# A change to a kernel

A Trainium2 kernel in raw Bass for eight cores. Each change is traced through the code before it is run; then its result is given, and at the end why.

## The inputs

From the reference program:

~~~python
kernel_name = 'mk_prb_d1_jaxref_r4_0fa56d'
~~~

The reference program's inputs, by name, type and shape, before any split over the cores:

~~~text
L0_attn_hidden_states: float32 [1, 2048, 512]
L0_attn_Wq: float32 [512, 512]
L0_attn_Wk: float32 [512, 512]
L0_attn_Wv: float32 [512, 512]
L0_attn_Wo: float32 [512, 512]
L0_attn_Wg1: float32 [16, 512]
L0_attn_Wg2: float32 [512, 16]
L0_attn_o_norm_weight: float32 [16]
L0_ffn_A: float32 [8, 64, 512]
L0_ffn_B: float32 [8, 512, 64]
L0_ffn_Wr: float32 [8, 512]
L0_ffn_br: float32 [8]
~~~

## The kernel

This version passes the check below. Parts that the changes do not touch are left out, as marked.

~~~python
from contextlib import ExitStack
import numpy as np
import concourse.bass as bass
from concourse import mybir
CORES = 8
P = 128
S = 2048
D = 512
NH = 32
HD = 16
HH = HD // 2
CH = 64
NCH = S // CH
# ... lines 14 to 16 left out
KT = D // P
ST = S // P
BW = 512
NB = S // BW
NQ = S // CORES
QT = NQ // P
VW = HD + 1
# ... lines 24 to 33 left out
HIT = 2.0e38
# ... lines 35 to 42 left out
Q_AT = {"C": 0, "D": CH, "B": 2 * CH, "A": 3 * CH}
KEYS = {"A": (192, 512), "B": (128, 1024), "C": (64, 1536), "D": (0, 2048)}
RUN0 = [("B", i) for i in range(2)] + [("C", i) for i in range(3)]
RUN1 = [("A", 0)] + [("D", i) for i in range(4)]
NP_ = len(RUN0)
assert all(KEYS[q][1] == BW * sum(1 for r in RUN0 + RUN1 if r[0] == q) for q in "ABCD")
# ... lines 49 to 63 left out
for _g, _banks in enumerate(GROUPS):
    for _b, _tiles in enumerate(_banks):
        _at = _b * BW
# ... lines 67 to 69 left out
        assert _at <= (_b + 1) * BW and (_at == (_b + 1) * BW or _b == len(_banks) - 1)
# ... lines 71 to 79 left out
UNITS = [(1, g, n) for n in range(NB - 1) for g in range(2)] + [(1, 0, NB - 1), (0, 0, 0), (1, 1, NB - 1), (0, 1, 0)]
# ... lines 81 to 92 left out
def unit_width(u):
    return BW if UNITS[u][0] else NQ
# ... lines 95 to 128 left out
def build(nc, x, xt, xq, wqkv, wlr, wg2, wo, wa, wb, onorm, br, rope, ropeq, krows, cbias, fut, perm, identf, identb, tri,
# ... lines 130 to 133 left out
    xr = x.rearrange("(n p) d -> p n d", p=P)
    xqr = xq.rearrange("(n p) d -> p n d", p=P)
    outr = out.rearrange("(n p) d -> p n d", p=P)
    with ExitStack() as ctx:
        def sb(name, shape, dt):
            return ctx.enter_context(nc.sbuf_tensor(name, shape, dt))
        def sem(name):
            return ctx.enter_context(nc.semaphore(name))
        ps = ctx.enter_context(nc.psum_tensor("ps", [P, 8, BW], F32))
        ARENA = 15750
        arena = sb("arena", [P, ARENA], F32)
        place = {"A": 0, "B": 0}
        def carve(stage, words):
            at = place[stage]
            place[stage] = at + words
            assert place[stage] <= ARENA, (stage, place)
            return arena[:, at:at + words]
        xh = sb("xh", [P, 2, KT, BW], F32R)
        xl = sb("xl", [P, 2, KT, BW], F32R)
        wh = sb("wh", [P, 2, KT, D], F32R)
        wl = sb("wl", [P, 2, KT, D], F32R)
        xnq = sb("xnq", [P, KT, NQ], F32)
        idf = sb("idf", [P, P], F32)
        idb = sb("idb", [P, P], BF16)
        tri_sb = sb("tri_sb", [P, CH], BF16)
        own_sb = sb("own_sb", [P, 2, P], BF16)
        cbias_sb = sb("cbias_sb", [P, QT, NCH], F32)
        fut_sb = sb("fut_sb", [P, QT, NCH], BF16)
        pick_sb = sb("pick_sb", [P, QT, NP_], F32)
        lr = sb("lr", [P, NQ], F32)
        vall = sb("vall", [P, NH * ST * VW], F32)
        v4 = vall[:].rearrange("p (h t w) -> p h t w", h=NH, t=ST)
        kstack = sb("kstack", [P, RING, S], BF16)
        qstack = sb("qstack", [P, NH, NQ], BF16)
        mstack = sb("mstack", [P, NH, NCH], BF16)
        maskq = sb("maskq", [P, NH, QT, NCH], BF16)
# ... lines 170 to 175 stand in the diff
        wa_sb = wq_sb
        rot = carve("A", 8 * BW).rearrange("p (s k c) -> p s k c", s=4, k=2)
        cs = carve("A", 4 * BW).rearrange("p (s k c) -> p s k c", s=2, k=2)
        csq = carve("A", 2 * NQ).rearrange("p (k c) -> p k c", k=2)
        parts = carve("A", 4 * NPART * BW).bitcast(BF16).rearrange("p (s k a c) -> p s k a c", s=4, k=2, a=NPART)
        wlr_sb = carve("A", KT * 24).rearrange("p (k n) -> p k n", k=KT)
        stats = carve("A", 4 * 6).rearrange("p (t k) -> p t k", t=4)
        mv = carve("A", 4 * 2).rearrange("p (t k) -> p t k", t=4)
        rstd = carve("A", NB * 4).rearrange("p (n t) -> p n t", n=NB)
        LP = NE + 7
        lg = carve("A", QT * LP).rearrange("p (t e) -> p t e", t=QT)
        lghit = carve("A", QT * LP).rearrange("p (t e) -> p t e", t=QT)
        lmax8 = carve("A", QT * 8).rearrange("p (t e) -> p t e", t=QT)
        lexp = carve("A", QT * NE).rearrange("p (t e) -> p t e", t=QT)
        lsum = carve("A", QT)
        br_sb = carve("A", NE)
        wg2_sb = carve("A", D)
        ew = sb("ew", [P, QT, NE], F32)
        ksum = sb("ksum", [P, 4, NCH], F32)
        kmT = cs[:, 0].rearrange("p k c -> p (k c)")[:, 0:4 * P]
        kmean = sb("kmean", [P, 4, NCH], F32)
        kmp = sb("kmp", [P, 4, NPART, NCH], BF16)
        perm_sb = sb("perm_sb", [P, NCH], F32)
        PROBS = 3
        prob = carve("B", PROBS * 2 * BW).rearrange("p (s c) -> p s c", s=PROBS)
        stage = carve("B", 2 * HB * NQ).rearrange("p (s c) -> p s c", s=2 * HB)
        sq_first = carve("B", KT * NQ)
        hw = sq_first.rearrange("p (t n) -> p t n", t=QT)
        assert place["B"] == KT * D + 4 * 2 * BW
        sig = carve("B", KT * NQ).rearrange("p (k c) -> p k c", k=KT)
        merged = carve("B", 2 * NQ).rearrange("p (s c) -> p s c", s=2)
        GW = NCH + TOPK
        gate = carve("B", HB * QT * GW).rearrange("p (h t c) -> p h t c", h=HB, t=QT)
        ghit = carve("B", HB * QT * GW).rearrange("p (h t c) -> p h t c", h=HB, t=QT)
        top8 = carve("B", HB * QT * 8).rearrange("p (h t c) -> p h t c", h=HB, t=QT)
        mxp = carve("B", 2 * NP_).rearrange("p (s k) -> p s k", s=2)
        mxs = carve("B", QT * NP_).rearrange("p (t k) -> p t k", t=QT)
        sel_sb = carve("B", 2 * 32).rearrange("p (s k) -> p s k", s=2)
        means_sb = carve("B", 2 * 32).rearrange("p (s k) -> p s k", s=2)
        onorm_sb = carve("B", 2)
        scratch = carve("B", 1)
        norm = carve("B", QT * NH).rearrange("p (t n) -> p t n", t=QT)
        wo_sb = carve("B", KT * D).rearrange("p (k n) -> p k n", k=KT)
        xres = carve("B", QT * D).rearrange("p (t d) -> p t d", t=QT)
        u_sb = carve("B", KT * NQ).rearrange("p (k c) -> p k c", k=KT)
        assert place["B"] >= 8704 + 2 * NPART * BW
        wb_sb = carve("B", KT * D).rearrange("p (k n) -> p k n", k=KT)
        esum = carve("B", QT * D).rearrange("p (t d) -> p t d", t=QT)
        hm = stage[:, 0:KT, :]
        late = qstack[:].rearrange("p h c -> p (h c)").bitcast(F32)
        sq_at = [sq_first[:, NQ * i:NQ * (i + 1)] for i in range(NHB // 2)] + [late[:, NQ * i:NQ * (i + 1)] for i in range(NHB // 2)]
        z = late[:, KT * NQ:2 * KT * NQ].rearrange("p (k c) -> p k c", k=KT)
        wide = late[:, 3 * KT * NQ:3 * KT * NQ + QT * D].rearrange("p (t n) -> p t n", t=QT)
        ms_sb = late[:, 2 * KT * NQ:2 * KT * NQ + NQ]
        osb = late[:, 2 * KT * NQ:2 * KT * NQ + QT * D].rearrange("p (t d) -> p t d", t=QT)
        wah, wal = xh[:, 0], xl[:, 0]
        xnh, xnl = wh[:, 0, :, 0:NQ], wl[:, 0, :, 0:NQ]
        woh, wol = wh[:, 1], wl[:, 1]
        zh, zl = xh[:, 1, :, 0:NQ], xl[:, 1, :, 0:NQ]
        ld_x = [sem(f"ld_x{i}") for i in range(NB)]
        ld_xt = sem("ld_xt")
        ld_xt0 = [sem(f"ld_xt0_{i}") for i in range(KT)]
        mean_set = sem("mean_set")
        w_mean = sem("w_mean")
        w_centred = sem("w_centred")
        spread_done = sem("spread_done")
        folded = sem("folded")
        xq_ready = sem("xq_ready")
        ld_id = sem("ld_id")
        ld_wk = [sem(f"ld_wk{i}") for i in range(KT)]
        ld_wv = sem("ld_wv")
        ld_rope = [sem(f"ld_rope{i}") for i in range(2)]
        ld_ropeq = sem("ld_ropeq")
        ld_wq = sem("ld_wq")
        ld_small = sem("ld_small")
        ld_const = sem("ld_const")
        ld_rows = sem("ld_rows")
        ld_wb = sem("ld_wb")
        ld_res = sem("ld_res")
        ld_b = sem("ld_b")
        ld_gate = sem("ld_gate")
        wh_done = sem("wh_done")
        wl_done = sem("wl_done")
        wlv_done = sem("wlv_done")
        xh_done = sem("xh_done")
        ln_step = sem("ln_step")
        ln_sqrt = sem("ln_sqrt")
        ln_inv = sem("ln_inv")
        tp_done = sem("tp_done")
        x_split = sem("x_split")
# ... lines 266 to 335 left out
            b = 2 + 2 * (i % 2)
            return ps[:, b:b + 2, :].rearrange("p b c -> p (b c)")
        PV = ps[:, 6, 0:NQ]
        MISC = ps[:, 7, :]
        MISCB = MISC.bitcast(BF16)
        block = ctx.enter_context(nc.Block())
        def lowest(ops, eng, v):
            wd = unit_width(v)
            eng.wait_ge(mid_done, v + 1)
            wait(eng, lo_done, v)
            ops.tensor_tensor(parts[:, v % 4, :, 2, 0:wd], rot[:, v % 4, :, 0:wd], parts[:, v % 4, :, 1, 0:wd],
                              ALU.subtract).then_inc(lo_done, 1)
        def residual(ops, eng, v):
            w, g, n = UNITS[v]
            wd = unit_width(v)
            eng.wait_ge(hi_done, v + 1)
            wait(eng, ks_done, sum(1 for i in UNITS[:v + 1] if i[0]))
            wait(eng, res_done, v)
            ops.tensor_tensor(rot[:, v % 4, :, 0:wd], rot[:, v % 4, :, 0:wd], parts[:, v % 4, :, 0, 0:wd],
                              ALU.subtract).then_inc(res_done, 1)
        def masked(ops, eng, bt):
            eng.wait_ge(tk_step, 3 * bt + 3)
            mq = maskq[:, HB * bt:HB * bt + HB, :, :]
            ops.tensor_scalar(mq, ghit[:, :, :, 0:NCH], HIT, MASK, ALU.is_lt, ALU.mult).then_inc(mk_step, 1)
            eng.wait_ge(mk_step, bt + 1)
            ops.tensor_tensor(mq, mq, fut_sb[:].unsqueeze(1).broadcast_to((P, HB, QT, NCH)), ALU.add).then_inc(mask_ready, 1)
# ... lines 362 to 371 stand in the diff
                sp.dma_start(raw[:, 0, k, :], wqkv[1, :, k, :]).then_inc(ld_wk[k], 16)
            for k in range(KT):
                sp.dma_start(xt_sb[:, k, :], xt[:, k, 0:BW]).then_inc(ld_xt0[k], 16)
            sp.dma_start(raw[:, 1], wqkv[2]).then_inc(ld_wv, 16)
# ... lines 376 to 381 stand in the diff
            sp.dma_start(br_sb, br.partition_broadcast(P)).then_inc(ld_small, 16)
            sp.dma_start(perm_sb[0:NCH, :], perm).then_inc(ld_small, 16)
# ... lines 384 to 390 stand in the diff
                             (fut_sb[:], fut), (pick_sb[:], pick)):
                sp.dma_start(dst, src).then_inc(ld_const, 16)
            sp.wait_ge(proj_read, first_unit(0) + 2)
            load_rope(2)
            def load_parts(dst, src, done):
                for a, (r0, r1) in enumerate(PART_ROWS):
                    n = (r1 - r0) // HD
                    sp.dma_start(dst[r0:r1], src[a].unsqueeze(1).broadcast_to((HD, n) + tuple(src.shape[2:]))).then_inc(done, 16)
            def load_stack(h):
                load_parts(kstack[:, h % RING, :], k_parts[:, h], ld_stack[h % RING])
            def store_parts(u):
                w, g, n = UNITS[u]
                sp.wait_ge(lo_done, u + 1)
                wd = unit_width(u)
                dst = (q_parts, k_parts)[w]
                for half in range(2):
                    sp.dma_start(
                        dst[:, 16 * g:16 * g + 16].rearrange("a h (d two) c -> two (h d) a c", two=2)
# ... lines 409 to 420 stand in the diff
                store_parts(u)
            def store_means(g):
                sp.wait_ge(km_step, 4 * (g + 1))
                sp.dma_start(m_parts[16 * g:16 * g + 16].rearrange("h (d two) a c -> (h d) two (a c)", two=2),
                             kmp[:, 2 * g:2 * g + 2, :, :].rearrange("p i a c -> p i (a c)")).then_inc(st_km[g], 16)
            def load_means(g):
                sp.wait_ge(st_km[g], 16)
                for a, (r0, r1) in enumerate(PART_ROWS):
                    n = (r1 - r0) // HD
                    for i in range(n):
                        sp.dma_start(mstack[r0 + i:r1:n, 16 * g:16 * g + 16, :],
                                     m_parts[16 * g:16 * g + 16, :, a, :].rearrange("h d c -> d h c")).then_inc(ld_m[g], 16)
            def load_queries(g):
                for s, n in slot_uses(0, g):
                    sp.wait_ge(st_part[s], 32 * n)
                for r0, r1 in PART_ROWS:
                    n = (r1 - r0) // HD
                    for a in range(n):
                        sp.dma_start(qstack[r0 + a:r1:n, 16 * g:16 * g + 16, :],
                                     q_parts[a, 16 * g:16 * g + 16].rearrange("h d c -> d h c")).then_inc(ld_q[g], 16)
            sp.wait_ge(proj_done, NU)
            sp.dma_start(wa_sb, wa).then_inc(ld_gate, 16)
            store_parts(6)
            store_means(0)
            store_parts(7)
            load_means(0)
            sp.wait_ge(ln_step, 3 * NB)
# ... lines 448 to 463 left out
            sp.wait_ge(x_split, NB * KT)
# ... lines 465 to 480 left out
        def _(pe):
# ... lines 482 to 493 left out
            def spread(n):
                if n == 0:
                    pe.wait_ge(ld_id, 16)
                pe.wait_ge(ln_inv, n + 1)
                wait(pe, v_read, (0, 4, 8, 8)[n])
                wait(pe, folded, n)
                for t in range(4):
                    mm = pe.matmul(ps[:, ROW_BANK, t * P:(t + 1) * P], rstd[:, n, t:t + 1].broadcast_to((P, P)), idf[:],
                                   start=True, stop=True)
                mm.then_inc(spread_done, 1)
            def turn_queries():
                pe.wait_ge(xq_ready, 1)
                for k in range(KT):
                    for t in range(QT):
                        mm = pe.transpose(ps[:, TURN_BANK + k // 2, (k % 2) * NQ + t * P:(k % 2) * NQ + (t + 1) * P],
                                          x_sb[:, t, k * P:(k + 1) * P], idf[:])
                mm.then_inc(tp_done, 1)
            def project_first(u):
                for k in range(KT):
                    pe.wait_ge(wl_done, k + 1)
                    pe.wait_ge(x_split, k + 1)
                    for half in range(2):
                        m = 2 * UNITS[u][1] + half
                        for a, b in ((wh, xh), (wl, xh), (wh, xl)):
                            mm = pe.matmul(pbank(u, half), a[:, 0, k, m * P:(m + 1) * P], b[:, 0, k, :],
                                           start=(k == 0 and a is wh and b is xh), stop=(k == KT - 1 and b is xl))
                mm.then_inc(proj_done, 1)
            def project_keys(u, half):
# ... lines 522 to 525 left out
                for k in range(KT):
                    if half == 0:
                        pe.wait_ge(wl_done, k + 1)
                        pe.wait_ge(x_split, KT * n + k + 1)
                    for a, b in ((wh, xh), (wl, xh), (wh, xl)):
                        mm = pe.matmul(pbank(u, half), a[:, 0, k, m * P:(m + 1) * P], b[:, n % 2, k, :],
                                       start=(k == 0 and a is wh and b is xh), stop=(k == KT - 1 and b is xl))
# ... lines 533 to 544 left out
            def v_tile(t):
# ... lines 546 to 553 left out
                for k in range(KT):
                    for a, b in ((xh, wh), (xh, wl), (xl, wh)):
                        mm = pe.matmul(ps[:, V_BANKS[t % len(V_BANKS)], :], a[:, n % 2, k, at:at + P], b[:, 1, k, :],
                                       start=(k == 0 and a is xh and b is wh), stop=(k == KT - 1 and a is xl))
# ... lines 558 to 613 left out
            def piece(h, n):
# ... lines 615 to 621 left out
                for quad in range(4):
                    q, r = (RUN0, RUN1)[quad // 2][n]
                    at, o = 32 * quad, S1[i % 2][32 * quad:32 * quad + 32, :]
                    key, q0 = KEYS[q][0] + BW * r, Q_AT[q] + 32 * (quad % 2)
                    mm = pe.matmul(o, qstack[0:P - 1, h, q0:q0 + 32], kstack[0:P - 1, h % RING, key:key + BW],
# ... lines 627 to 657 left out
            def turn_means(g):
                pe.wait_ge(ks_done, key_sums_before(UNITS.index((1, g, NB - 1)) + 1))
# ... lines 660 to 665 left out
                for i in range(2 * g, 2 * g + 2):
                    mm = pe.matmul(MISC[:, i * NCH:(i + 1) * NCH], kmT[0:NCH, i * P:(i + 1) * P], perm_sb[0:NCH, :],
                                   start=True, stop=True)
                mm.then_inc(misc_done, 1)
            def first_gates_ready():
                pe.wait_ge(ld_q[0], 96)
                pe.wait_ge(ld_const, 16 * 6)
            def gate_factor():
                pe.wait_ge(proj_read, NU)
                pe.wait_ge(ld_gate, 32)
                for j in range(KT):
                    pe.matmul(ps[:, 2 + j // 2, (j % 2) * NQ:(j % 2 + 1) * NQ], wg2_sb[0:HD, j * P:(j + 1) * P], lr[0:HD, :],
                              start=True, stop=True).then_inc(g_done, 1)
            keep_busy(WARM_UP)
            weight_mean(0)
            project_first(0)
            weight_mean(1)
            project_keys(1, 0)
            project_keys(1, 1)
            spread(0)
            turn_queries()
            for n in range(NB - 1):
                if n:
                    u = first_unit(n)
                    project_keys(u, 0)
                    project_keys(u, 1)
# ... lines 692 to 703 stand in the diff
            project_keys(8, 1)
            turn_means(0)
            project_queries(9)
            order_means(0)
            v_tile(8)
            turn_logits()
            v_tile(9)
            turn_means(1)
            v_tile(10)
            order_means(1)
            v_tile(11)
            gate_factor()
            v_tile(12)
            first_gates_ready()
            first_gates(0)
            v_tile(13)
            v_tile(14)
            first_gates(1)
            v_tile(15)
            def expert(t):
                if t == 0:
                    pe.wait_ge(sig_done, 2)
                    pe.wait_ge(xn_split, 1)
                for k in range(KT):
                    if t == 0:
                        pe.wait_ge(wa_split, k + 1)
# ... lines 730 to 824 left out
                    pe.wait_ge(s1_read, len(S1_USES))
                    mean_squares([0, 2, 4, 6, 1, 3, 5])
                if h == NH - 1:
                    turn_squares(0)
                if h < NH:
                    values(h, 0)
                if h + 2 < NH:
                    piece(h + 2, 4)
                if merge_after(h) is not None:
                    merge(merge_after(h))
                if h == HB - 1:
                    pe.wait_ge(ld_b, 16 * 4)
            mean_squares([NHB - 1])
            for j in range(KT - 1):
                widen(j)
            turn_squares(1)
            output(0)
            widen(KT - 1)
            for j in range(1, KT):
                output(j)
        @block.scalar
        def _(act):
            def deviations(n):
                act.wait_ge(ln_step, 3 * n + 3)
                nc.scalar.activation(rstd[:, n, :], rstd[:, n, :], ACT.Sqrt).then_inc(ln_sqrt, 1)
            def token_high(b, k):
                if b == 0:
                    act.wait_ge(ld_xt0[k], 16)
                else:
# ... lines 854 to 860 stand in the diff
            def query_rows():
                act.wait_ge(tp_done, 1)
                turned = ps[:, TURN_BANK:TURN_BANK + 2, :].rearrange("p b (k c) -> p (b k) c", c=NQ)
                nc.scalar.copy(xnq[:, :, 0:CH], turned[:, :, CH:2 * CH])
                nc.scalar.copy(xnq[:, :, CH:2 * CH], turned[:, :, 0:CH])
                nc.scalar.copy(xnq[:, :, 2 * CH:NQ], turned[:, :, 2 * CH:NQ]).then_inc(xnq_ready, 1)
            def v_copy(t):
                if t == 0:
                    act.wait_ge(ones_set, 1)
                if t % 4 == 0:
                    act.wait_ge(ln_inv, t // 4 + 1)
                act.wait_ge(v_done, t + 1)
                nc.scalar.activation(v4[:, :, t, 0:HD], ps[:, V_BANKS[t % len(V_BANKS)], :].rearrange("p (h d) -> p h d", h=NH),
                                     ACT.Copy, scale=rstd[:, t // 4, t % 4:t % 4 + 1]).then_inc(v_read, 1)
            def high(u):
                wd = unit_width(u)
                act.wait_ge(rot_done, u + 1)
                if u >= 4:
                    act.wait_ge(st_part[u % 4], 32 * (u // 4))
                nc.scalar.copy(parts[:, u % 4, :, 0, 0:wd], rot[:, u % 4, :, 0:wd]).then_inc(hi_done, 1)
            def middle(u):
                wd = unit_width(u)
                act.wait_ge(res_done, u + 1)
                nc.scalar.copy(parts[:, u % 4, :, 1, 0:wd], rot[:, u % 4, :, 0:wd]).then_inc(mid_done, 1)
            act.wait_ge(mean_set, 1)
            nc.scalar.activation(mv[:, 0, 0:1], mean_sb[:, 0:1], ACT.Sqrt).then_inc(sqrt_loaded, 1)
            for k in range(KT):
                weight_high(k)
                token_high(0, k)
            deviations(0)
            for i in range(2):
                act.wait_ge(w_centred, KT + i + 1)
                nc.scalar.copy(wh[:, 1, 2 * i:2 * i + 2, :].rearrange("p k n -> p (k n)"),
# ... lines 894 to 936 stand in the diff
            high(9)
            middle(8)
            v_copy(9)
            middle(9)
            turned_means(1)
            act.wait_ge(ld_gate, 32)
            nc.scalar.copy(xnh, xnq[:]).then_inc(xn_high, 1)
            v_copy(10)
            v_copy(11)
            nc.scalar.copy(wah, wa_sb).then_inc(wa_high, 1)
            act.wait_ge(rt_step, 3)
            nc.scalar.activation(lexp, lexp, ACT.Exp).then_inc(rt_exp, 1)
            for i in range(2):
                act.wait_ge(g_done, 2 * i + 2)
                nc.scalar.activation(sig[:, 2 * i:2 * i + 2, :].rearrange("p k c -> p (k c)"), ps[:, 2 + i, :],
                                     ACT.Sigmoid).then_inc(sig_done, 1)
            for t in range(12, ST):
                v_copy(t)
            def first_mask_rows():
                act.wait_ge(misc_done, misc_at("masks", 0) + 1)
                nc.scalar.copy(qstack[KR:P, 0:HB, :].rearrange("p h c -> p (h c)"), MISCB[KR:P, :]).then_inc(misc_read, 1)
            def max_rows(h):
                act.wait_ge(misc_done, misc_at("max", h) + 1)
                heads = rows_of(h)
                nc.scalar.copy(qstack[KR:P, h:heads[-1] + 1:2, :],
                               MISCB[KR:P, 0:NQ * len(heads)].rearrange("p (h c) -> p h c", c=NQ)).then_inc(misc_read, 1)
            def hidden(i):
                act.wait_ge(ht_done, i + 1)
                nc.scalar.copy(hm[:, :, i * P:(i + 1) * P], ps[:, 4 + i, :].rearrange("p (k c) -> p k c", k=KT)).then_inc(hm_done, 1)
            def expert_sums(t):
                act.wait_ge(e_done, t + 1)
                nc.scalar.copy(esum[:, t, :], ps[:, 4 + t, :]).then_inc(e_read, 1)
# ... lines 969 to 982 left out
            def evacuate(h):
# ... lines 984 to 986 left out
                nc.scalar.copy(stage[:, h % (2 * HB), :], PV).then_inc(pv_read, 1)
            def merged_rows(bt):
# ... lines 989 to 991 left out
                nc.scalar.copy(merged[:, bt % 2, :], MISC[:, 0:NQ]).then_inc(misc_read, 1)
# ... lines 993 to 1007 left out
                if h < NH:
                    exponential(h, 1)
                if h + 1 < NH:
                    max_rows(h + 1)
                if h < NH:
                    exponential(h, 2)
            merged_rows(NHB - 1)
            def output_high(j):
                act.wait_ge(z_done, j + 1)
                nc.scalar.copy(zh[:, j, :], z[:, j, :]).then_inc(z_high, 1)
            act.wait_ge(ms_done, 2)
            nc.scalar.copy(ms_sb[32 * (KT - 1):P, :], ps[32 * (KT - 1):P, 1, 0:NQ]).then_inc(ms_read, 1)
            output_high(0)
            roots(1)
            output_high(1)
            output_high(2)
            output_high(3)
        @block.vector
        def _(dve):
            def centre(k):
                dve.wait_ge(w_mean, 1)
                nc.vector.tensor_tensor(raw[:, 0, k, :], raw[:, 0, k, :], ps[:, W_MEAN[0], :], ALU.subtract).then_inc(w_centred, 1)
            def centre_pair(i):
                dve.wait_ge(w_mean, 2)
                nc.vector.tensor_tensor(raw[:, 1, 2 * i:2 * i + 2, :], raw[:, 1, 2 * i:2 * i + 2, :],
                                        ps[:, W_MEAN[1], :].unsqueeze(1).broadcast_to((P, 2, D)), ALU.subtract).then_inc(w_centred, 1)
# ... lines 1034 to 1040 stand in the diff
                    cp = nc.vector.bn_aggr(mv[:, t, :], stats[:, t, :])
                cp.then_inc(ln_step, 1)
                dve.wait_ge(ln_step, 3 * n + 2)
                nc.vector.tensor_scalar(rstd[:, n, :], mv[:, :, 1], LN_EPS, None, ALU.add).then_inc(ln_step, 1)
            def inverse_deviations(n):
                dve.wait_ge(ln_sqrt, n + 1)
                nc.vector.reciprocal(rstd[:, n, :], rstd[:, n, :]).then_inc(ln_inv, 1)
            def normalise_queries():
                dve.wait_ge(ln_inv, 1)
                for t in range(QT):
                    cp = nc.vector.tensor_scalar(x_sb[:, t, :], x_sb[:, t, :], mv[:, t, 0:1], rstd[:, 0, t:t + 1],
                                                 ALU.subtract, ALU.mult)
                cp.then_inc(xq_ready, 1)
            def fold(n):
                dve.wait_ge(ld_rope[n % 2], 16 * (n // 2 + 1))
                dve.wait_ge(spread_done, n + 1)
                nc.vector.tensor_tensor(cs[:, n % 2], cs[:, n % 2], ps[:, ROW_BANK, :].unsqueeze(1).broadcast_to((P, 2, BW)),
                                        ALU.mult).then_inc(folded, 1)
            def route():
                nc.vector.memset(lg[:, :, NE:LP], SENT)
                nc.vector.memset(lmax8, SENT)
                dve.wait_ge(ld_small, 48)
                dve.wait_ge(misc_done, misc_at("logits", 0) + 1)
                nc.vector.tensor_tensor(
                    lg[:, :, 0:NE], MISC[:, 0:48].rearrange("p (t r) -> p t r", t=QT)[:, :, 16:16 + NE],
                    br_sb.unsqueeze(1).broadcast_to((P, QT, NE)), ALU.add).then_inc(misc_read, 1)
                dve.wait_ge(misc_read, misc_at("logits", 0) + 1)
                nc.vector.tensor_reduce(lmax8[:, :, 0:1], lg[:, :, 0:NE], AX.X, ALU.max).then_inc(rt_step, 1)
                dve.wait_ge(rt_step, 1)
                for t in range(QT):
                    cp = nc.vector.match_replace(lghit[:, t, :], lmax8[:, t, :], lg[:, t, :], HIT)
                cp.then_inc(rt_step, 1)
                nc.vector.tensor_tensor(lexp, lg[:, :, 0:NE], lmax8[:, :, 0:1].broadcast_to((P, QT, NE)),
                                        ALU.subtract).then_inc(rt_step, 1)
            def route_weight():
                dve.wait_ge(rt_exp, 1)
                nc.vector.tensor_reduce(lsum, lexp, AX.X, ALU.add).then_inc(rt_step, 1)
                dve.wait_ge(rt_step, 4)
                nc.vector.tensor_scalar(lsum, lsum, float(RANK), None, ALU.mult).then_inc(rt_step, 1)
                dve.wait_ge(rt_step, 5)
                nc.vector.reciprocal(lsum, lsum).then_inc(rt_step, 1)
                dve.wait_ge(rt_step, 6)
                nc.vector.scalar_tensor_tensor(out=ew[:], in0=lghit[:, :, 0:NE], scalar=HIT,
                                               in1=lsum.unsqueeze(2).broadcast_to((P, QT, NE)),
                                               op0=ALU.is_equal, op1=ALU.mult).then_inc(rt_step, 1)
            def weight_low(k):
                dve.wait_ge(wh_done, k + 1)
                nc.vector.tensor_tensor(wl[:, 0, k, :], raw[:, 0, k, :], wh[:, 0, k, :].bitcast(F32), ALU.subtract).then_inc(wl_done, 1)
# ... lines 1089 to 1095 stand in the diff
                wd = unit_width(u)
                if w:
                    dve.wait_ge(folded, n + 1)
                else:
                    dve.wait_ge(ld_ropeq, 16)
                dve.wait_ge(proj_done, u + 1)
                wait(dve, rot_done, u - 1)
                lo, hi = pbank(u, 0), pbank(u, 1)
                tab = cs[:, n % 2] if w else csq
                cos, sin = tab[:, 0], tab[:, 1]
                pr = prod[:, u % 2, :, 0:wd]
                nc.vector.tensor_tensor(pr[:, 0], lo, cos, ALU.mult)
                nc.vector.tensor_tensor(pr[:, 1], hi, sin, ALU.mult)
                nc.vector.tensor_tensor(pr[:, 2], lo, sin, ALU.mult)
                nc.vector.tensor_tensor(pr[:, 3], hi, cos, ALU.mult).then_inc(proj_read, 1)
            def key_sums(v):
                w, g, n = UNITS[v]
                dve.wait_ge(rot_done, v + 1)
                nc.vector.tensor_reduce(ksum[:, 2 * g:2 * g + 2, 8 * n:8 * n + 8],
                                        rot[:, v % 4].rearrange("p a (c k) -> p a c k", k=CH), AX.X,
                                        ALU.add).then_inc(ks_done, 1)
            nc.vector.memset(mean_sb, 1.0 / D).then_inc(mean_set, 1)
            for k in range(KT):
                centre(k)
            for k in range(KT):
                weight_low(k)
                token_low(0, k)
            dve.wait_ge(sqrt_loaded, 1)
            statistics(0)
            inverse_deviations(0)
# ... lines 1126 to 1159 stand in the diff
            rotate(7)
            key_sums(6)
            rotate(8)
            def split_means(g):
                at = misc_at("km ordered", g)
                dve.wait_ge(misc_done, at + 1)
                here = slice(2 * g, 2 * g + 2)
                sums = MISC[:, 2 * g * NCH:(2 * g + 2) * NCH].rearrange("p (i c) -> p i c", i=2)
                nc.vector.tensor_scalar(kmp[:, here, 0, :], sums, 1.0 / CH, None, ALU.mult).then_inc(km_step, 1)
                dve.wait_ge(km_step, 4 * g + 1)
                nc.vector.scalar_tensor_tensor(out=kmean[:, here, :], in0=sums, scalar=1.0 / CH, in1=kmp[:, here, 0, :],
                                               op0=ALU.mult, op1=ALU.subtract).then_inc(km_step, 1)
                nc.vector.scalar_tensor_tensor(out=kmp[:, here, 1, :], in0=sums, scalar=1.0 / CH, in1=kmp[:, here, 0, :],
                                               op0=ALU.mult, op1=ALU.subtract).then_inc(misc_read, 1)
                dve.wait_ge(km_step, 4 * g + 2)
                dve.wait_ge(misc_read, at + 1)
                nc.vector.tensor_tensor(kmp[:, here, 2, :], kmean[:, here, :], kmp[:, here, 1, :], ALU.subtract).then_inc(km_step, 2)
            rotate(9)
            split_means(0)
            key_sums(8)
            route()
            residual(nc.vector, dve, NU - 1)
            split_means(1)
            lowest(nc.vector, dve, NU - 1)
            route_weight()
            dve.wait_ge(xn_high, 1)
# ... lines 1186 to 1198 left out
            def largest(bt, r):
# ... lines 1200 to 1203 left out
                for t in range(QT):
                    cp = nc.vector.max(top8[:, r, t, :], gate[:, r, t, 0:NCH])
                if r == HB - 1:
                    cp.then_inc(tk_step, 1)
            def chosen(bt, r):
# ... lines 1209 to 1213 left out
                for t in range(QT):
                    cp = nc.vector.match_replace(ghit[:, r, t, :], top8[:, r, t, :], gate[:, r, t, :], HIT)
                if r == HB - 1:
                    cp.then_inc(tk_step, 1)
# ... lines 1218 to 1296 left out
                    nc.vector.tensor_copy(ms_sb[0:32 * (KT - 1), :], ps[0:32 * (KT - 1), 1, 0:NQ]).then_inc(ms_read, 1)
            evacuate(NH - 1)
            def output_low(j):
                dve.wait_ge(z_high, j + 1)
                nc.vector.tensor_tensor(zl[:, j, :], z[:, j, :], zh[:, j, :].bitcast(F32), ALU.subtract).then_inc(z_split, 1)
            inverse(0)
            normed(0)
            normed(1)
            output_low(0)
            inverse(1)
            normed(2)
            output_low(1)
            normed(3)
            output_low(2)
            output_low(3)
            dve.wait_ge(res_ready, 1)
            for t in range(QT):
                dve.wait_ge(o_done, t + 1)
                nc.vector.tensor_tensor(osb[:, t, :], ps[:, 6 * t, :], xres[:, t, :], ALU.add).then_inc(o_read, 1)
        @block.gpsimd
        def _(pool):
            for i in range(2):
                pool.wait_ge(wh_done, KT + i + 1)
                nc.gpsimd.tensor_tensor(wl[:, 1, 2 * i:2 * i + 2, :].rearrange("p k n -> p (k n)"),
                                        raw[:, 1, 2 * i:2 * i + 2, :].rearrange("p k n -> p (k n)"),
                                        wh[:, 1, 2 * i:2 * i + 2, :].rearrange("p k n -> p (k n)").bitcast(F32),
# ... lines 1323 to 1328 stand in the diff
                pool.wait_ge(proj_read, u + 1)
                wait(pool, lo_done, u - 3)
                pr = prod[:, u % 2, :, 0:wd]
                nc.gpsimd.tensor_tensor(rot[:, u % 4, 0, 0:wd], pr[:, 0], pr[:, 1], ALU.subtract)
                nc.gpsimd.tensor_tensor(rot[:, u % 4, 1, 0:wd], pr[:, 2], pr[:, 3], ALU.add).then_inc(rot_done, 1)
            for n in range(2):
                u = first_unit(n)
                rotation_sums(u)
                rotation_sums(u + 1)
                for v in (u, u + 1):
                    residual(nc.gpsimd, pool, v)
                for v in (u, u + 1):
                    lowest(nc.gpsimd, pool, v)
            rotation_sums(4)
            residual(nc.gpsimd, pool, 4)
            rotation_sums(5)
            lowest(nc.gpsimd, pool, 4)
            rotation_sums(6)
            residual(nc.gpsimd, pool, 5)
            lowest(nc.gpsimd, pool, 5)
            rotation_sums(7)
            residual(nc.gpsimd, pool, 6)
            residual(nc.gpsimd, pool, 7)
            lowest(nc.gpsimd, pool, 6)
            lowest(nc.gpsimd, pool, 7)
            rotation_sums(8)
# ... lines 1355 to 1392 left out
def kernel(L0_attn_hidden_states, L0_attn_Wq, L0_attn_Wk, L0_attn_Wv, L0_attn_Wo, L0_attn_Wg1, L0_attn_Wg2,
# ... lines 1394 to 1400 left out
    x = np.asarray(L0_attn_hidden_states).reshape(NCH, CH, D)
    halves = np.arange(D).reshape(2, 16, 2, HH).transpose(0, 2, 1, 3).reshape(-1)
# ... lines 1403 to 1406 left out
    after = np.arange(CH)[None, :] > np.arange(CH)[:, None]
# ... lines 1408 to 1427 left out
    rows = np.arange(D).reshape(KT, 2, HB, HD).transpose(0, 2, 1, 3).reshape(-1)
    shared = {
        "wqkv": wqkv, "wlr": wlr, "wg2": np.ascontiguousarray(np.asarray(L0_attn_Wg2).T[:, rows]),
        "wo": tiled(np.asarray(L0_attn_Wo).T[rows]), "wa": tiled(np.asarray(L0_ffn_A).reshape(NE * RANK, D).T),
        "wb": tiled(np.asarray(L0_ffn_B).transpose(0, 2, 1).reshape(NE * RANK, D)),
# ... lines 1433 to 1441 left out
    for c in range(CORES):
# ... lines 1443 to 1452 left out
        maps.append({
            "x": np.ascontiguousarray(x[keys].reshape(S, D)), "xt": tiled(x[keys].reshape(S, D).T), "xq": np.ascontiguousarray(x[mine].reshape(NQ, D)),
# ... lines 1455 to 1458 left out
    names = ["x", "xt", "xq", "wqkv", "wlr", "wg2", "wo", "wa", "wb", "onorm", "br", "rope", "ropeq", "krows", "cbias", "fut",
# ... lines 1460 to 1462 left out
    out = nc.dram_tensor("out", (NQ, D), F32, kind="ExternalOutput").ap()
    build(nc, *args, out)
    r = run_bass_kernel_spmd(nc, maps, core_ids=list(range(CORES)))
    y = np.empty((NCH, CH, D), np.float32)
    for c in range(CORES):
        y[queries[c]] = r.results[c]["out"].reshape(QT * 2, CH, D)
    return y.reshape(1, S, D)
~~~

## The check

Each version is built for the chip and then run in the instruction-level simulator with its race detector on. The run must end, and the outputs must be finite and agree with the reference within bounds. A version can fail by a data race, a semaphore race, a deadlock, NaN or inf, wrong values, a read of memory that it has not written, or a refusal by the build. The simulator fills memory that was never written with NaN and refuses most reads of bytes that still belong to an earlier tile.

## Change 1, to the kernel above

~~~diff
--- before.py
+++ after.py
@@ -170,6 +170,11 @@
         raw = vall[:, 0:2 * KT * D].rearrange("p (w k n) -> p w k n", w=2, k=KT)
         tokens = qstack[:].rearrange("p h c -> p (h c)").bitcast(F32).rearrange("p (s t d) -> p s t d", s=2, d=D)
         x_sb, xt_sb = tokens[:, 0], tokens[:, 1]
+        early = vall[:, 2 * KT * D:4 * KT * D].rearrange("p (s t d) -> p s t d", s=2, d=D)
+        def x_of(n):
+            return early[:, 0] if n == 1 else x_sb
+        def xt_of(n):
+            return early[:, 1] if n == 1 else xt_sb
         mean_sb = maskq[:].rearrange("p h t c -> p (h t c)").bitcast(F32)[:, 0:P]
         wq_sb = carve("A", KT * D).rearrange("p (k n) -> p k n", k=KT)
         prod = kstack[:].rearrange("p s c -> p (s c)").bitcast(F32).rearrange("p (s k c) -> p s k c", s=2, k=4)
@@ -362,10 +367,11 @@
         @block.sync
         def _(sp):
             def load_x(b):
-                sp.dma_start(x_sb, xr[:, 4 * b:4 * b + 4, :]).then_inc(ld_x[b], 16)
+                sp.dma_start(x_of(b), xr[:, 4 * b:4 * b + 4, :]).then_inc(ld_x[b], 16)
             def load_xt(b):
-                sp.wait_ge(x_split, KT * b)
-                sp.dma_start(xt_sb, xt[:, :, b * BW:(b + 1) * BW]).then_inc(ld_xt, 16)
+                if b > 1:
+                    sp.wait_ge(x_split, KT * (1, 3)[b - 2])
+                sp.dma_start(xt_of(b), xt[:, :, b * BW:(b + 1) * BW]).then_inc(ld_xt, 16)
             def load_rope(n):
                 sp.dma_start(cs[:, n % 2], rope[:, :, n * BW:(n + 1) * BW]).then_inc(ld_rope[n % 2], 16)
             for k in range(KT):
@@ -376,6 +382,7 @@
             load_x(0)
             sp.dma_start(idf[:], identf).then_inc(ld_id, 16)
             load_rope(0)
+            load_x(1)
             load_xt(1)
             load_rope(1)
             sp.dma_start(wlr_sb, wlr).then_inc(ld_small, 16)
@@ -384,7 +391,7 @@
             sp.dma_start(wg2_sb[0:HD, :], wg2).then_inc(ld_gate, 16)
             load_xt(2)
             sp.wait_ge(tp_done, 1)
-            load_x(1)
+            load_x(2)
             sp.dma_start(wq_sb, wqkv[0]).then_inc(ld_wq, 16)
             sp.dma_start(csq, ropeq).then_inc(ld_ropeq, 16)
             for dst, src in ((idb[:], identb), (tri_sb[:], tri), (own_sb[:], own), (cbias_sb[:], cbias),
@@ -409,12 +416,10 @@
                         [half][:, :, n * BW:n * BW + wd],
                         parts[:, u % 4, half, :, 0:wd]).then_inc(st_part[u % 4], 16)
             load_xt(3)
-            sp.wait_ge(ln_step, 3 * 2)
-            load_x(2)
+            sp.wait_ge(ln_step, 3 * 3)
+            load_x(3)
             store_parts(0)
             store_parts(1)
-            sp.wait_ge(ln_step, 3 * 3)
-            load_x(3)
             sp.wait_ge(proj_read, first_unit(1) + 2)
             load_rope(3)
             for u in range(2, 6):
@@ -692,12 +697,13 @@
                     spread(n)
                     project_keys(u + 1, 0)
                     project_keys(u + 1, 1)
+                if n == NB - 2:
+                    spread(NB - 1)
                 if n < NB - 2:
                     for t in range(4 * n, 4 * n + 4):
                         v_tile(t)
             project_keys(6, 0)
             project_keys(6, 1)
-            spread(NB - 1)
             low_rank()
             project_queries(7)
             project_keys(8, 0)
@@ -854,7 +860,7 @@
                     act.wait_ge(ld_xt, 16 * b)
                 if b > 1 and k == 0:
                     act.wait_ge(v_done, 4 * (b - 1))
-                nc.scalar.copy(xh[:, b % 2, k, :], xt_sb[:, k, :]).then_inc(xh_done, 1)
+                nc.scalar.copy(xh[:, b % 2, k, :], xt_of(b)[:, k, :]).then_inc(xh_done, 1)
             def weight_high(k):
                 act.wait_ge(w_centred, k + 1)
                 nc.scalar.copy(wh[:, 0, k, :], raw[:, 0, k, :]).then_inc(wh_done, 1)
@@ -894,43 +900,43 @@
                                raw[:, 1, 2 * i:2 * i + 2, :].rearrange("p k n -> p (k n)")).then_inc(wh_done, 1)
             for k in range(KT):
                 token_high(1, k)
+            deviations(1)
             query_rows()
             v_copy(0)
             high(0)
             v_copy(1)
+            v_copy(2)
             high(1)
+            v_copy(3)
             middle(0)
-            v_copy(2)
-            deviations(1)
-            middle(1)
-            v_copy(3)
             for k in range(KT):
                 token_high(2, k)
+            middle(1)
+            deviations(2)
             high(2)
             v_copy(4)
+            high(3)
             v_copy(5)
-            high(3)
-            deviations(2)
+            middle(2)
             v_copy(6)
-            middle(2)
+            middle(3)
+            deviations(3)
             v_copy(7)
             for k in range(KT):
                 token_high(3, k)
-            middle(3)
             high(4)
-            deviations(3)
             middle(4)
             high(5)
             high(6)
             middle(5)
             act.wait_ge(misc_done, misc_at("low rank", 0) + 1)
             nc.scalar.copy(lr[0:24, :], MISC[0:24, 0:NQ]).then_inc(misc_read, 1)
-            high(7)
-            middle(6)
             def turned_means(g):
                 act.wait_ge(misc_done, misc_at("km turned", g) + 1)
                 nc.scalar.copy(kmT[0:NCH, 2 * g * P:(2 * g + 2) * P], MISC[0:NCH, 2 * g * P:(2 * g + 2) * P]).then_inc(misc_read, 1)
             turned_means(0)
+            high(7)
+            middle(6)
             middle(7)
             high(8)
             v_copy(8)
@@ -1034,7 +1040,7 @@
             def statistics(n):
                 dve.wait_ge(ld_x[n], 16)
                 for t in range(4):
-                    cp = nc.vector.bn_stats(stats[:, t, :], x_sb[:, t, :])
+                    cp = nc.vector.bn_stats(stats[:, t, :], x_of(n)[:, t, :])
                 cp.then_inc(ln_step, 1)
                 dve.wait_ge(ln_step, 3 * n + 1)
                 for t in range(4):
@@ -1089,7 +1095,7 @@
             def token_low(b, k):
                 n = KT * b + k
                 dve.wait_ge(xh_done, n + 1)
-                nc.vector.tensor_tensor(xl[:, b % 2, k, :], xt_sb[:, k, :], xh[:, b % 2, k, :].bitcast(F32),
+                nc.vector.tensor_tensor(xl[:, b % 2, k, :], xt_of(b)[:, k, :], xh[:, b % 2, k, :].bitcast(F32),
                                         ALU.subtract).then_inc(x_split, 1)
             def rotate(u):
                 w, g, n = UNITS[u]
@@ -1126,34 +1132,32 @@
             normalise_queries()
             centre_pair(0)
             centre_pair(1)
+            statistics(1)
             for k in range(KT):
                 token_low(1, k)
+            inverse_deviations(1)
             fold(0)
             rotate(0)
             rotate(1)
             key_sums(0)
             key_sums(1)
-            statistics(1)
-            inverse_deviations(1)
+            statistics(2)
             for k in range(KT):
                 token_low(2, k)
+            inverse_deviations(2)
             fold(1)
             rotate(2)
             rotate(3)
             key_sums(2)
             key_sums(3)
-            statistics(2)
-            inverse_deviations(2)
-            token_low(3, 0)
-            token_low(3, 1)
+            statistics(3)
+            inverse_deviations(3)
+            for k in range(KT):
+                token_low(3, k)
             fold(2)
             rotate(4)
-            token_low(3, 2)
-            token_low(3, 3)
-            statistics(3)
             key_sums(4)
             rotate(5)
-            inverse_deviations(3)
             key_sums(5)
             fold(3)
             rotate(6)
@@ -1323,6 +1327,8 @@
                                         ALU.subtract).then_inc(wlv_done, 1)
             pool.wait_ge(wlv_done, 2)
             pool.wait_ge(wl_done, KT)
+            pool.wait_ge(x_split, 2 * KT)
+            pool.wait_ge(ln_step, 3 + 1)
             nc.gpsimd.memset(v4[:, :, :, HD:VW], 1.0).then_inc(ones_set, 1)
             def rotation_sums(u):
                 wd = unit_width(u)
~~~

### Trace

1. The hunks, in order.
 - `early` is `vall[:, 4096:8192]`. `x_of(1)` and `xt_of(1)` point at its halves; other blocks keep `x_sb` and `xt_sb`.
 - `load_x` and `load_xt` use them. The `x_split` wait before `load_xt(b)` was 4b; it is now none for b=1, 4 for b=2 and 12 for b=3.
 - `load_x(1)` moves before `load_xt(1)`, `load_x(2)` moves behind `tp_done`, and `load_x(3)` goes behind `ln_step` 9.
 - PE: `spread(3)` moves into the n=2 trip.
 - ACT: `token_high` reads `xt_of(b)`; `deviations`, `v_copy`, `middle`, `high` and `turned_means(0)` are reordered.
 - DVE: `statistics` and `token_low` read the new views; `statistics(n)` and `inverse_deviations(n)` come earlier.
 - Pool: two new waits, `x_split` 8 and `ln_step` 4, before the memset of ones.

2. Space and aliases. `vall` has 32·16·17 = 8704 words; `raw` takes 0 to 4095 and `early` 4096 to 8191. Each half is 4·512 = 2048 words, the size of a block. It is an alias, so nothing grows. Who else writes those words? `v4[:, :, t, 0:HD]` spans all heads, as does the memset of column 16. The memset waits `x_split` 8 (all `token_low(1, k)` finished) and `ln_step` 4 (the last `bn_stats` of block 1, with VectorE strict FIFO). ACT's reads of `xt_of(1)` finish before `xh_done` lets `token_low` run. `v_copy(0)` waits `ones_set`. Reuse of `early` is covered.

3. Does the new Pool wait close a cycle? `ones_set` needs `token_low(1, 3)` and `statistics(1)`. ACT issues `token_high(1, k)` before `v_copy(0)`, and SP issues both block-1 loads without a wait. No cycle.

4. Reuse of `x_sb`. `load_x(2)` waits `tp_done` 1, by when the transposes have read the normalised rows, which `statistics(0)` and `normalise_queries()` preceded. `load_x(3)` waits `ln_step` 9, after `statistics(2)`. Every block has its own `ld_x[b]`, so overlapping x loads cannot meet one another's waits.

5. Reuse of `xt_sb`. `load_xt(2)` waits `x_split` 4: `token_low(0, 3)` has finished, and `xh_done` put the ACT reads before it. Data in `xt_sb` is safe. `load_xt(3)` waits 12, after `token_low(2, 3)`. Safe too.

6. Semaphore `ld_xt` is single for blocks 1, 2 and 3. The reader is `act.wait_ge(ld_xt, 16 * b)`, so block 1 waits 16, block 2 waits 32 and block 3 waits 48. Can the increments of `load_xt(2)` reach 16 along with those of `load_xt(1)`?
 - Before the change, `load_xt(2)` waited `x_split` 8. That required `token_low(1, 3)`, hence `token_high(1, 3)`, hence ACT having passed `ld_xt` 16 already. The loads were serial.
 - Now `load_xt(2)` waits `x_split` 4. The chain behind 4 is `token_low(0, 3)`, `xh_done` 4, `token_high(0, 3)` and `ld_xt0[3]`. None of it touches `ld_xt`.

7. Does anything on SP between the two order them? The lines are `load_xt(1)`, `load_rope(1)`, the `wlr_sb`, `br_sb`, `perm_sb` and `wg2_sb` loads, then `load_xt(2)`. These lines run without a gap and hold no wait. The first wait after `load_xt(1)` is the `x_split` 4 itself. Both DMAs come from SP, but the Trainium skill's page "DMA: Bandwidth & Descriptors" says completion is not FIFO per issuing engine. It also says that two in-flight DMAs sharing one semaphore let a wait for the first pass on the second's early increments. Here 10 from the first and 6 from the second make 16. ACT then reads `early[:, 1]` before it has all landed. The data hazard on block 1 follows from the same missing order.

8. Is this only the usual grouped count? `ld_small` is waited at 48, `ld_gate` at 32 and `ld_const` at 96: those waits take the total of their groups. `ld_xt` is waited at an intermediate value, 16, while two DMAs can be outstanding. `ld_rope` does not share that form: it has two semaphores, and `load_rope(2)` follows `proj_read` 2, behind `fold(0)`. The suspicion stands.

9. The third load: `x_split` 12 requires `token_high(2, 3)`, behind the ACT wait for 32. So 48 is unambiguous, and only the pair 1 and 2 is faulty.

10. Statistics order. `statistics(1)` overwrites `mv` only after its wait for `ln_step` 4, raised by its own last `bn_stats`, which DVE issues after `normalise_queries()`, and `rstd` is indexed by n. `deviations(1)` follows `token_high(1, k)`, which needs only the load. `inverse_deviations(1)` then gets `ln_sqrt` 2. For block 2, `deviations(2)` is behind `middle(1)`. Pool's `residual(1)` needs `ks_done` 2, from `key_sums(1)` before `statistics(2)`. It goes forward.

11. `spread(3)` waits `v_read` 8, `folded` 3 and `ln_inv` 4. ACT passes `v_copy(7)` before `token_high(3, k)`, and PE issued `v_tile(7)` in trip n=1. `fold(2)` comes before `rotate(4)`, and `deviations(3)` waits `ln_step` 12 from `statistics(3)`, whose load needs only `x_split` 12 and `ln_step` 9. No cycle.

12. `turned_means(0)` before `high(7)`: PE's `turn_means(0)` needs `key_sums(6)`, so `rotation_sums(6)`. Pool reaches that after `lowest(4)`, which needs `middle(4)`, earlier on ACT. `rotate(7)` before it needs `rot_done` 6, also available. `kmT` lies in `cs[:, 0]`, last read by `rotate(5)`. No cycle is visible; some waits inside PE helpers are left out.

13. Forecast. Buffer reuse and the reordered queues close. What remains is `ld_xt`: the wait for 16 can be met by increments of block 1 or block 2, on the printed lines. The race detector should name the semaphore first; the unordered read of `early[:, 1]` is its consequence. The chance of a pass is that the detector treats these SP transfers as ordered.

Verdict before the run: it fails with a semaphore race (chance of passing: 10 in 100).

### Result

The version failed with a semaphore race.

~~~text
SemaphoreRace: Activation (I-3852) waits for semaphore $104 ld_xt >= 16, which can be met by SP (I-65) (incremented it to 16) and also by SP (I-72) (incremented it to 32): on hardware the wait may pass after either.
~~~

## Trying a fix

Steps 6 and 7 found it: I-65 is block 1's `xt` load and I-72 block 2's, both raising `ld_xt`, $104, while Activation's I-3852 waits for 16. The later load must follow the earlier count; a wait in `load_xt` supplies this without another semaphore.

~~~diff
--- before.py
+++ after.py
@@ -372,4 +372,5 @@
                 if b > 1:
                     sp.wait_ge(x_split, KT * (1, 3)[b - 2])
+                    sp.wait_ge(ld_xt, 16 * (b - 1))
                 sp.dma_start(xt_of(b), xt[:, :, b * BW:(b + 1) * BW]).then_inc(ld_xt, 16)
             def load_rope(n):
~~~

Block 2's load is issued only after `ld_xt` reaches 16, which then only block 1's load can supply, so its increments are ordered after those that ACT counts. Block 3 likewise follows 32. `load_xt(1)` has no wait, so the new SP wait closes no cycle, and the looser `x_split` 4 and the early buffers stay. No space or semaphore is added. The remaining risk is a second fault in the reordered queues or left-out lines. Chance of passing: 86 in 100.

The patched version passed the check.

The run confirms that the added wait removes the race and that the reordered queues pass; the patched version was not run on a chip. The patch cures the fault but adds more order than needed: blocks 1 and 2 can no longer load `xt` at the same time, and the wait for 32 repeats what `x_split` 12 gives. "must follow the earlier count" is too strong: separate semaphores at `ld_xt`'s declaration, `load_xt` and `token_high` would also do.

## Why change 1 failed

A wait for a count on a shared semaphore must not be satisfiable by an increment that is ordered neither after the wait nor after the increments it counts; the message names the two loads that can meet the wait for 16. Before the change, `sp.wait_ge(x_split, KT * b)` kept block 2's load behind ACT's wait for block 1; the loosened wait, for 4, does not.

On a chip the result could be wrong (not run): the DMA page says two DMAs in flight on one semaphore can pass the first wait early, so ACT could copy `early[:, 1]` before it has fully landed.

The trace in hindsight. The forecast was right. Steps 6 and 7 decided it, and step 9 correctly cleared block 3: the patched version adds a wait for 32 there that `x_split` 12 already implies. The result settles step 13's doubt whether the detector treats the two SP transfers as ordered: it does not. Step 11's "needs only" is too narrow: on SP, `load_x(3)` also stands behind the waits for `tp_done` and `proj_read`, which closes no cycle, since DVE issues `rotate(0)` and `rotate(1)` before `statistics(3)`. Step 12 rested partly on PE helper lines left out; the patched version, which keeps the reordered queues, shows no deadlock there in the simulator.

To carry over. When a load is given a second buffer and its wait is loosened, check whether the old wait also kept two DMAs on one semaphore apart; if so, give each load that can be in flight its own semaphore, or issue the later load only after the reader's wait or after the earlier one's full count.
